# Graph convolution, then an edge-message layer, on 6250 nodes

A Trainium2 kernel in Tile, and a series of changes to it. Each change is traced through the code, then its result is given.

The kernel first counts node degrees, splits the normalised node table into bf16 terms and builds bit codes and keys for the edges. Under `tc.If(is_bad < 1)`, a loop over 196 quads makes adjacency blocks with one-hot matmuls, and `apply` and `reduce` turn them into sums for one column of 128 nodes at a time. Each finished group of columns goes through `node_steps`, a generator whose pieces `run_nodes` files as events one or two quads later, for bias, Gelu, residual, layer norm and the projection to `table1`. Inside `tc.manual_schedule`, PE, DVE, Activation and SP work in the order in which the code issues, while Tile supplies the semaphores and hands out slots. A general branch does the same work with gathers, and later blocks compute the edge messages and the node update.

## The inputs

The reference program's inputs, by name, type and shape:

~~~text
x: float32 [6250, 64]
src: int32 [200000]
dst: int32 [200000]
edge_attr_64: float32 [200000, 64]
L0_gnn_W: float32 [64, 64]
L0_gnn_b: float32 [64]
L1_gnn_msg_W1: float32 [192, 64]
L1_gnn_msg_b1: float32 [64]
L1_gnn_msg_W2: float32 [64, 64]
L1_gnn_msg_b2: float32 [64]
L1_gnn_upd_W1: float32 [128, 64]
L1_gnn_upd_b1: float32 [64]
L1_gnn_upd_W2: float32 [64, 64]
L1_gnn_upd_b2: float32 [64]
~~~

## The kernel

This version passes the check below. Parts that the changes do not touch are left out, as marked.

~~~python
from contextlib import ExitStack
import concourse.bass as bass
import concourse.tile as tile
from concourse import bass_isa, mybir
from concourse.bass import ds
from concourse.masks import make_identity
from concourse._compat import with_exitstack
F32 = mybir.dt.float32
BF16 = mybir.dt.bfloat16
F16 = mybir.dt.float16
I32 = mybir.dt.int32
AF = mybir.ActivationFunctionType
ALU = mybir.AluOpType
AX = mybir.AxisListType
PSUM = bass.MemoryType.PSUM
DRAM = bass.MemoryType.DRAM
DVE = mybir.EngineType.DVE
P = 128
J = 8
CE = P * J
RP, RB, RI = 125, 16, 100
RW = 7
G = 4
GS = 192
NS = 22
SJ = 28
SE = P * SJ
CAP = 120
RW_ = 72
# ... lines 30 to 48 left out
):
    nc = tc.nc
    N, D = x.shape
    (E,) = src.shape
    NQ = N // P
    LAST = N - NQ * P
    Q = NQ + 1
    NP = (Q + 1) * P
    C = -(-E // CE)
    TAIL = E - CE
    DONE = ((C - 1) * CE - TAIL) // J
    assert 0 < LAST < P and E > CE and ((C - 1) * CE - TAIL) % J == 0
    EB = NS * SE
    CD = -(-(E - EB) // CE)
    DDONE = (EB + (CD - 1) * CE - TAIL) // J
    assert EB < TAIL and (EB + (CD - 1) * CE - TAIL) % J == 0
    assert RP * RB * RI == E
    NB = -(-(Q * P // G) // P)
    PW = P // (2 * G)
    KA, KB = Q * G, Q * 2 * G
    EPS = 1e-5
    NG = 7
    STEPS = NG + 2
    groups = [(q, min(4, Q - q)) for q in range(0, Q, 4)]
    def reach(e):
        return e * N // E - 48
# ... lines 75 to 93 left out
    const = ctx.enter_context(tc.tile_pool(name="const", bufs=1))
    dram = ctx.enter_context(tc.tile_pool(name="dram", bufs=1, space=DRAM))
    def edges(v, c0, c1, e0=0):
        return v[e0 + c0 * CE : e0 + c1 * CE].rearrange("(c p j) -> p c j", p=P, j=J)
    def tail(v):
        return v[TAIL:E].rearrange("(p j) -> p j", j=J)
    keep = tc.tile_pool(name="keep", bufs=1)
    kp = keep.__enter__()
    count_pool = tc.tile_pool(name="cnt", bufs=1)
    cp = count_pool.__enter__()
    dstr = cp.tile([RP, RB, RI], I32, name="dstr")
    nc.sync.dma_start(dstr, dst.rearrange("(p b i) -> p b i", b=RB, i=RI))
    xs = const.tile([P, Q, D], F32, name="xs")
# ... lines 107 to 109 left out
    w0_sb = const.tile([D, D], F32, name="w0_sb")
    nc.sync.dma_start(w0_sb, w0)
    b0_sb = const.tile([P, D], F32, name="b0_sb")
    nc.sync.dma_start(b0_sb, b0[None, :].to_broadcast([P, D]))
    w1a = const.tile([D, D], F32, name="w1a")
    nc.sync.dma_start(w1a, mw1[:D])
    srcd = const.tile([P, CD, J], I32, name="srcd")
    nc.scalar.dma_start(srcd[:, : CD - 1, :], edges(src, 0, CD - 1, EB))
    nc.scalar.dma_start(srcd[:, CD - 1, :], tail(src))
    def with_bias(name, w, b):
        t = const.tile([D + 1, D], F32, name=name)
        nc.sync.dma_start(t[:D], w)
        nc.sync.dma_start(t[D : D + 1], b[None, :])
        return t
# ... lines 124 to 126 left out
    w1e = const.tile([P, 2 * D], F32, name="w1e")
# ... lines 128 to 130 left out
    u1 = const.tile([D, 2, D], F32, name="u1")
    nc.sync.dma_start(u1, uw1.rearrange("(h p) d -> p h d", p=D))
    ub1_sb = const.tile([D, 1], F32, name="ub1_sb")
    nc.sync.dma_start(ub1_sb, ub1[:, None])
    ident = const.tile([P, P], F32, name="ident")
    make_identity(nc, ident)
    ident_h = const.tile([P, P], F16, name="ident_h")
    nc.vector.tensor_copy(ident_h, ident)
    iota = const.tile([P, P], F32, name="iota")
    nc.gpsimd.iota(iota, pattern=[[1, P]], base=0, channel_multiplier=0,
                   allow_small_or_imprecise_dtypes=True)
    iota_h = const.tile([P, P], BF16, name="iota_h")
    nc.vector.tensor_copy(iota_h, iota)
    ident_b = const.tile([P, P], BF16, name="ident_b")
    nc.vector.tensor_copy(ident_b, ident)
    iota_k = const.tile([P, KB], F16, name="iota_k")
    nc.gpsimd.iota(iota_k, pattern=[[1, KB]], base=1, channel_multiplier=0,
                   allow_small_or_imprecise_dtypes=True)
    eps_sb = const.tile([P, 1], F32, name="eps_sb")
    nc.vector.memset(eps_sb, EPS)
    ones = const.tile([P, P], F32, name="ones")
    nc.vector.memset(ones, 1.0)
    w2u = const.tile([D + 1, D], F32, name="w2u")
    with tc.tile_pool(name="wu", bufs=1) as pool, tc.tile_pool(name="wu_ps", bufs=1, space=PSUM) as psum:
        pw = psum.tile([D, D + 1], F32, name="pw")
        nc.tensor.transpose(pw, w2, ident[: D + 1, : D + 1])
        w2t = pool.tile([D, D + 1], F32, name="w2t")
        nc.scalar.copy(w2t, pw)
        pu = psum.tile([D + 1, D], F32, name="pu")
        nc.tensor.matmul(pu, w2t, u1[:, 0, :], start=True, stop=True)
        nc.scalar.copy(w2u, pu)
    def layernorm_relu(pool, v, h, n):
        mean = pool.tile([P, n], F32, name="mean")
        nc.vector.tensor_reduce(mean, v, AX.X, ALU.add)
        nc.vector.tensor_scalar(mean, mean, 1.0 / D, None, op0=ALU.mult)
        xc = pool.tile([P, n, D], F32, name="xc")
        nc.vector.tensor_tensor(xc, v, mean[:, :, None].to_broadcast([P, n, D]), ALU.subtract)
        nc.scalar.activation(h, xc, AF.Square)
        var = pool.tile([P, n], F32, name="var")
        nc.vector.tensor_reduce(var, h, AX.X, ALU.add)
        std = pool.tile([P, n], F32, name="std")
        nc.scalar.activation(std, var, AF.Sqrt, bias=eps_sb, scale=1.0 / D)
        rstd = pool.tile([P, n], F32, name="rstd")
        nc.vector.reciprocal(rstd, std)
        nc.vector.scalar_tensor_tensor(h, xc, 0.0, rstd[:, :, None].to_broadcast([P, n, D]),
                                       op0=ALU.max, op1=ALU.mult)
    def bank(psum, bufs=3):
        return psum.tile([P, 512], F32, name="bank", bufs=bufs)
    def feature_major(psum, h, q0, n, bufs=3):
        for i, (q, k) in enumerate(blocks(4, n)):
            pt = bank(psum, bufs)[:D].rearrange("d (q p) -> d q p", q=4)
            for j in range(k):
                nc.tensor.transpose(pt[:, j, :], h[:, q + j, :], ident)
            (nc.vector.tensor_copy if i % 2 else nc.scalar.copy)(
                hT[:D, (q0 + q) * P : (q0 + q + k) * P],
                pt[:, :k, :].rearrange("d q p -> d (q p)"))
    def blocks(step, end=Q):
        return [(q, min(step, end - q)) for q in range(0, end, step)]
    xh = kp.tile([P, Q, D], F32, name="xh")
    dis = const.tile([P, Q], F32, name="dis")
    x1 = xs
    hT = const.tile([D + 1, NP], F32, name="hT")
    nc.gpsimd.memset(hT[:D, Q * P :], 0.0)
    nc.gpsimd.memset(hT[D : D + 1, :], 1.0)
    table0 = dram.tile([Q * P, D], F32, name="table0")
    table1 = dram.tile([Q * P, D], F32, name="table1")
    sorted_ = [dram.tile([CAP * Q + SE, RW_], F32, name=f"sorted{s}") for s in range(NS)]
    zero = kp.tile([P, 7 * RW_], F32, name="zero")
    nc.gpsimd.memset(zero, 0.0)
    def clear(s, b):
        if s < NS:
            nc.sync.dma_start(
                sorted_[s][: CAP * Q].rearrange("(r b h) d -> r b (h d)", b=Q // 7, h=7)[:, b],
                zero[:CAP])
# ... lines 205 to 207 left out
    def set_dis(pool, pdeg):
        deg = pool.tile([P, Q], F32, name="deg1")
        nc.vector.tensor_scalar(deg, pdeg, 1.0, None, op0=ALU.add)
        nc.scalar.activation(deg, deg, AF.Sqrt)
        nc.vector.reciprocal(dis, deg)
    def set_gs(psum, gs):
        for q, n in blocks(8):
            ph = psum.tile([P, 8, D], F32, name="ph", bufs=2)
            for i in range(n):
                nc.tensor.matmul(ph[:, i, :], hT[:D, (q + i) * P : (q + i + 1) * P], w0_sb,
                                 start=True, stop=True)
            nc.vector.tensor_tensor(gs[:, q : q + n, :], ph[:, :n, :],
                                    dis[:, q : q + n, None].to_broadcast([P, n, D]), ALU.mult)
    def node_steps(pool, psum, agg, q0, n):
        s = slice(q0, q0 + n)
        t = pool.tile([P, 7, D], F32, name="t")[:, :n]
        nc.vector.tensor_mul(t, agg, dis[:, s, None].to_broadcast([P, n, D]))
        nc.vector.tensor_add(t, t, b0_sb[:, None, :].to_broadcast([P, n, D]))
        yield "act"
        nc.scalar.activation(t, t, AF.Gelu)
        yield "dve"
        v = x1[:, s]
        nc.vector.tensor_add(v, xh[:, s], t)
        h = pool.tile([P, 7, D], F32, name="h1")[:, :n]
        mean = pool.tile([P, 7], F32, name="mean")[:, :n]
        nc.vector.tensor_reduce(mean, v, AX.X, ALU.add)
        nc.vector.tensor_scalar(mean, mean, 1.0 / D, None, op0=ALU.mult)
        xc = pool.tile([P, 7, D], F32, name="xc")[:, :n]
        nc.vector.tensor_tensor(xc, v, mean[:, :, None].to_broadcast([P, n, D]), ALU.subtract)
        yield "act"
        nc.scalar.activation(h, xc, AF.Square)
        yield "dve"
        var = pool.tile([P, 7], F32, name="var")[:, :n]
        nc.vector.tensor_reduce(var, h, AX.X, ALU.add)
        yield "act"
        std = pool.tile([P, 7], F32, name="std")[:, :n]
        nc.scalar.activation(std, var, AF.Sqrt, bias=eps_sb, scale=1.0 / D)
        yield "dve"
        rstd = pool.tile([P, 7], F32, name="rstd")[:, :n]
        nc.vector.reciprocal(rstd, std)
        nc.vector.scalar_tensor_tensor(h, xc, 0.0, rstd[:, :, None].to_broadcast([P, n, D]),
                                       op0=ALU.max, op1=ALU.mult)
        for q, k in blocks(4, n):
            yield "pe"
            pt = bank(psum)[:D].rearrange("d (q p) -> d q p", q=4)
            for i in range(k):
                nc.tensor.transpose(pt[:, i, :], h[:, q + i, :], ident)
            yield "act"
            nc.scalar.copy(hT[:D, (q0 + q) * P : (q0 + q + k) * P],
                           pt[:, :k, :].rearrange("d q p -> d (q p)"))
        yield "pe"
        pn = bank(psum)[:, : n * D].rearrange("p (q d) -> p q d", d=D)
        for i in range(n):
            nc.tensor.matmul(pn[:, i, :], hT[:D, (q0 + i) * P : (q0 + i + 1) * P], w1a,
                             start=True, stop=True)
        yield "act"
        a = pool.tile([P, 7, D], F32, name="a1")[:, :n]
        nc.scalar.copy(a, pn)
        nc.sync.dma_start(table1[q0 * P : (q0 + n) * P, :].rearrange("(q p) d -> p q d", p=P), a)
    key_a = kp.tile([P, NB * P], F32, name="key_a")
    key_b = kp.tile([P, NB * P // 2], F32, name="key_b")
    KS = 8
    CS = 2 * GS
    bits_d = [dram.tile([4, PW, KS, CS], BF16, name=f"bits{b}") for b in range(NB)]
    table = kp.tile([P, PW, P], BF16, name="table")
    hs = kp.tile([P, Q, 3, D], BF16, name="hs")
    bad_i = kp.tile([1, 1], I32, name="bad_i")
    upper_b = kp.tile([P, P], BF16, name="upper_b")
    with tc.tile_pool(name="tb", bufs=1) as tb:
        ti = tb.tile([P, 4], I32, name="ti")
# ... lines 278 to 280 left out
        tf = tb.tile([P, 3], F32, name="tf")
        nc.vector.tensor_copy(tf[:, :2], ti[:, 1:3])
        nc.vector.tensor_scalar(tf[:, 2:], tf[:, :1], float(KS - 1), None, op0=ALU.is_equal)
        num = tb.tile([P, P], I32, name="num")
        nc.gpsimd.iota(num, pattern=[[1, P]], base=0, channel_multiplier=0)
        nbit = tb.tile([P, KS, P], I32, name="nbit")
        for k in range(KS - 1):
            nc.vector.tensor_scalar(nbit[:, k, :], num, k, 1, op0=ALU.arith_shift_right,
                                    op1=ALU.bitwise_and)
        nc.vector.tensor_tensor(nbit[:, KS - 1, :], num, ti[:, 1:2].to_broadcast([P, P]),
                                ALU.arith_shift_right)
        nc.vector.tensor_scalar(nbit[:, KS - 1, :], nbit[:, KS - 1, :], 1, None,
                                op0=ALU.bitwise_and)
        own = tb.tile([P, 2, P], F32, name="own")
# ... lines 295 to 302 left out
        pair = tb.tile([P, PW], F32, name="pair")
        nc.vector.tensor_scalar(pair, iota[:, :PW], tf[:, 1:2], None, op0=ALU.is_equal)
        nc.vector.tensor_tensor(table, own[:, :1, :].to_broadcast([P, PW, P]),
                                pair[:, :, None].to_broadcast([P, PW, P]), ALU.mult)
    degs = kp.tile([P, Q], F32, name="degs")
    miss = kp.tile([P, 2], F32, name="miss")
    with tc.tile_pool(name="oh", bufs=3) as oh, tc.tile_pool(name="d_ps", bufs=1, space=PSUM) as psum:
        rel = cp.tile([P, RB, RI], BF16, name="rel")
        nc.vector.memset(rel, -1.0)
        basef = cp.tile([P, RB], F32, name="basef")
        nc.vector.memset(basef, float(NP))
        nc.vector.tensor_copy(basef[:RP], dstr[:, :, 0])
        relf = cp.tile([RP, RB, RI], F32, name="relf")
        nc.vector.tensor_tensor(relf, dstr, basef[:RP, :, None].to_broadcast([RP, RB, RI]),
                                ALU.subtract)
        nc.vector.tensor_scalar(rel[:RP], relf, -1.0, float(RW), op0=ALU.max, op1=ALU.min)
        cnt = cp.tile([P, RW, RB], F32, name="cnt")
        for k in range(RW):
            eq = oh.tile([P, RB, RI], BF16, name="eq")
            nc.vector.tensor_scalar(eq, rel, float(k), None, op0=ALU.is_equal)
            half = oh.tile([P, RB, RI // 2], BF16, name="half")
            nc.vector.tensor_add(half, eq[:, :, : RI // 2], eq[:, :, RI // 2 :])
            nc.vector.tensor_reduce(cnt[:, k, :], half, AX.X, ALU.add)
        nodei = cp.tile([P, RW, RB], I32, name="nodei")
        for k in range(RW):
            nc.vector.tensor_scalar(nodei[:, k], basef, float(k), None, op0=ALU.add)
        ti = cp.tile([P, RW, RB], I32, name="ti")
        nhi = cp.tile([P, RW, RB], F32, name="nhi")
        nlo = cp.tile([P, RW, RB], F32, name="nlo")
# ... lines 332 to 335 left out
        pdeg = psum.tile([P, Q], F32, name="pdeg")
        n_items = RW * RB
        for c in range(n_items):
            k, b = divmod(c, RB)
            ol = oh.tile([P, P], BF16, name="ol")
            oq = oh.tile([P, Q], BF16, name="oq")
# ... lines 342 to 346 left out
        out_of = cp.tile([P, 2], F32, name="out_of")
# ... lines 348 to 355 left out
    with tc.tile_pool(name="pre", bufs=1) as pre, tc.tile_pool(name="oh", bufs=2) as oh, \
         tc.tile_pool(name="pre_ps", bufs=1, space=PSUM) as psum:
        set_dis(pre, degs)
        upper = pre.tile([P, P], F32, name="upper")
# ... lines 360 to 362 left out
        pst = psum.tile([P, Q], F32, name="pst", bufs=1)
        nc.tensor.matmul(pst, upper, degs, start=True, stop=True)
        pto = psum.tile([P, Q], F32, name="pto", bufs=1)
        nc.tensor.matmul(pto, ones, degs, start=True, stop=True)
        tot = pre.tile([P, Q], F32, name="tot")
        nc.vector.tensor_copy(tot, pto)
        upto = pre.tile([P, Q], F32, name="upto")
        nc.vector.tensor_tensor_scan(upto, ones[:, :Q], tot, 0.0, op0=ALU.mult, op1=ALU.add)
        start = pre.tile([P, 4 * NB], F32, name="start")
# ... lines 372 to 374 left out
        dpad = pre.tile([P, 4 * NB], F32, name="dpad")
        nc.vector.memset(dpad, 0.0)
        nc.vector.tensor_copy(dpad[:, :Q], degs)
        pick = pre.tile([P, 2, P // G], F32, name="pick")
# ... lines 379 to 384 left out
        pgr = psum.tile([P, 2, NB], F32, name="pgr", bufs=1)
# ... lines 386 to 389 left out
        gstart = pre.tile([P, NB], I32, name="gstart")
        nc.vector.tensor_scalar(gstart, pgr[:, 0, :], float(E - GS), None, op0=ALU.min)
        gcount = pre.tile([P, NB], F32, name="gcount")
        nc.vector.tensor_copy(gcount, pgr[:, 1, :])
        gsrc = pre.tile([P, NB, GS], I32, name="gsrc")
        gdst = pre.tile([P, NB, GS], I32, name="gdst")
# ... lines 396 to 400 left out
        h0 = pre.tile([P, Q, D], F32, name="h0")
# ... lines 402 to 404 left out
        gs = pre.tile([P, Q, D], F32, name="gs")
        set_gs(psum, gs)
        rest = pre.tile([P, Q, D], F32, name="xc")
# ... lines 408 to 411 left out
        gbase_i = pre.tile([P, NB], I32, name="gbase_i")
        nc.gpsimd.iota(gbase_i, pattern=[[G * P, NB]], base=0, channel_multiplier=G)
        gbase = pre.tile([P, NB], F32, name="gbase")
        nc.vector.tensor_copy(gbase, gbase_i)
        odd_i = pre.tile([P, 1], I32, name="odd_i")
        nc.vector.tensor_scalar(odd_i, gbase_i[:, :1], G, None, op0=ALU.bitwise_and)
        odd = pre.tile([P, 1], F32, name="odd")
        nc.vector.tensor_copy(odd, odd_i)
        found = pre.tile([P, NB], F32, name="found")
        lows = []
        for i in range(2):
            t = pre.tile([P, 2, KS, GS], BF16, name=f"lows{i}")
            nc.gpsimd.memset(t[:, :, KS - 1, :], 1.0)
            lows.append(t)
        for b0_, n in blocks(2, NB):
            s = slice(b0_, b0_ + n)
            d4 = oh.tile([P, 2, GS], F32, name="d4", bufs=2)
            nc.vector.tensor_tensor(d4[:, :n], gdst[:, s], gbase[:, s, None].to_broadcast([P, n, GS]),
                                    ALU.subtract)
            ok = oh.tile([P, 2, GS], F32, name="ok", bufs=2)
# ... lines 432 to 435 left out
            hi = oh.tile([P, 2, GS], I32, name="hi", bufs=2)
            nc.vector.tensor_scalar(hi[:, :n], gsrc[:, s], 7, None, op0=ALU.arith_shift_right)
            lo = lows[b0_ // 2 % 2]
            li = oh.tile([P, 2, KS - 1, GS], I32, name="li", bufs=1)
# ... lines 440 to 449 left out
            ka = oh.tile([P, 2, P], F32, name="ka", bufs=2)
            nc.vector.scalar_tensor_tensor(ka[:, :n], hi[:, :n, :P], float(G), d4[:, :n, :P],
                                           op0=ALU.mult, op1=ALU.add)
            kb = oh.tile([P, 2, GS - P], F32, name="kb", bufs=2)
# ... lines 454 to 456 left out
            kt = oh.tile([P, 2, 2, P], F16, name="kt", bufs=2)
# ... lines 458 to 463 left out
            for i, to in enumerate((key_a, key_b)):
                pk = psum.tile([P, 2, P], F16, name="pk")
# ... lines 466 to 478 left out
        pbad = psum.tile([1, 2], F32, name="pst", bufs=1)
        nc.tensor.matmul(pbad, ones[:, :1], miss, start=True, stop=True)
        bad = pre.tile([1, 1], F32, name="bad")
        nc.vector.tensor_reduce(bad, pbad, AX.X, ALU.add)
        nc.vector.tensor_scalar(bad_i, bad, 0.0, None, op0=ALU.is_gt)
    sel = const.tile([P, CD, J], F32, name="sel")
    nsel = const.tile([P, CD], F32, name="nsel")
    ends = const.tile([P, 2, CD], F32, name="ends")
    at_i = const.tile([1, NS + CD], I32, name="at_i")
    more_i = const.tile([1, 1], I32, name="more_i")
    nc.vector.memset(more_i, 1)
    flag = kp.tile([P, NS + 1], F32, name="flag")
    bits = kp.tile([P, NS, SJ, 2], I32, name="bits")
    hib = kp.tile([P, NS, SJ], BF16, name="hib")
    with tc.tile_pool(name="win", bufs=1) as win, \
         tc.tile_pool(name="win_ps", bufs=1, space=PSUM) as psum:
        dstd = win.tile([P, CD, J], I32, name="dstd")
        nc.sync.dma_start(dstd[:, : CD - 1, :], edges(dst, 0, CD - 1, EB))
        nc.sync.dma_start(dstd[:, CD - 1, :], tail(dst))
        dstb = win.tile([P, NS, SJ], I32, name="dstb")
        srcb = win.tile([P, NS, SJ], I32, name="srcb")
        nc.sync.dma_start(dstb, dst[:EB].rearrange("(s p j) -> p s j", p=P, j=SJ))
        nc.scalar.dma_start(srcb, src[:EB].rearrange("(s p j) -> p s j", p=P, j=SJ))
        top = win.tile([P, P], F32, name="top")
        nc.gpsimd.memset(top, 0.0)
        nc.gpsimd.memset(top[:1], 1.0)
        lead = win.tile([P, NS + CD], F32, name="lead")
        nc.vector.tensor_copy(lead[:, :NS], dstb[:, :, 0])
        nc.vector.tensor_copy(lead[:, NS:], dstd[:, :, 0])
        pbase = psum.tile([P, NS + CD], F32, name="pbase")
        nc.tensor.matmul(pbase, top, lead, start=True, stop=True)
        base = win.tile([P, NS + CD], F32, name="base")
        nc.vector.tensor_copy(base, pbase)
        nc.vector.tensor_scalar(at_i, base[:1], float(NP - P), 0.0, op0=ALU.min, op1=ALU.max)
        off = win.tile([P, CD, J], F32, name="off")
        nc.vector.tensor_tensor(off, dstd, base[:, NS:, None].to_broadcast([P, CD, J]), ALU.subtract)
        offb = win.tile([P, NS, SJ], F32, name="offb")
# ... lines 516 to 520 left out
        third = win.tile([P, CD, J], BF16, name="third")
        nc.vector.tensor_tensor(third, off, last, ALU.not_equal)
        nc.vector.tensor_mul(third, third, sel)
        more = win.tile([P, 6], F32, name="more")
        want = win.tile([P, NS + CD], F32, name="want")
# ... lines 526 to 546 left out
    class General:
        def __init__(self, pool):
            self.dsti = pool.tile([P, C, J], I32, name="dsti", bufs=1)
            self.srci = pool.tile([P, C, J], I32, name="srci", bufs=1)
# ... lines 551 to 554 left out
            self.dstf = pool.tile([P, C, J], F32, name="dstf", bufs=1)
            self.rel = pool.tile([P, C, J], F32, name="rel", bufs=1)
            self.at = pool.tile([P, C], F32, name="at", bufs=1)
            self.at_i = pool.tile([1, C], I32, name="at_ig", bufs=1)
            with tc.tile_pool(name="gw", bufs=1) as win:
                nc.vector.tensor_copy(self.dstf, self.dsti)
                least = win.tile([P, C], F32, name="least")
                most = win.tile([P, C], F32, name="most")
                nc.vector.tensor_reduce(least, self.dstf, AX.X, ALU.min, negate=True)
                nc.vector.tensor_reduce(most, self.dstf, AX.X, ALU.max)
                nleast = win.tile([P, C], F32, name="nleast")
                amost = win.tile([P, C], F32, name="amost")
# ... lines 567 to 569 left out
                span = win.tile([P, C], F32, name="span")
                nc.vector.tensor_add(span, amost, nleast)
                widest = win.tile([1, 1], I32, name="widest")
                nc.vector.tensor_reduce(widest, span[:1], AX.X, ALU.max)
                quot = win.tile([1, 1], I32, name="quot")
                nc.vector.tensor_scalar(quot, widest, 7, None, op0=ALU.arith_shift_right)
                passes_sb = pool.tile([1, 1], I32, name="passes_sb", bufs=1)
# ... lines 577 to 582 left out
        def windows(self):
            nc.vector.tensor_tensor(self.rel, self.dstf,
                                    self.at[:, :, None].to_broadcast([P, C, J]), ALU.subtract)
            nc.vector.tensor_scalar(self.at_i, self.at[:1], float(NP - P), 0.0, op0=ALU.min,
                                    op1=ALU.max)
        def next_windows(self):
            nc.vector.tensor_scalar(self.at, self.at, float(P), None, op0=ALU.add)
    def window_of(at_i, c):
        return nc.values_load(at_i[0:1, c : c + 1], engines=[DVE], min_val=0, max_val=NP - P,
                              skip_runtime_bounds_check_because="it is clamped to this range")
    def one_hot(pool, c, rel):
        m = pool.tile([P, J, P], F32, name="m", bufs=3)
        for j in range(J):
            nc.vector.tensor_scalar(m[:, j, :], iota, rel[:, c, j : j + 1], None, op0=ALU.is_equal)
        return m
    def gather(pool, c, srci, table, bufs=4):
        g = pool.tile([P, J, D], F32, name="g", bufs=bufs)
        for j in range(J):
            nc.gpsimd.indirect_dma_start(
                out=g[:, j, :], out_offset=None, in_=table[:, :],
                in_offset=bass.IndirectOffsetOnAxis(ap=srci[:, c, j : j + 1], axis=0))
        return g
    def section_events(pool, psum, at, pace, placed):
        qs = pool.tile([P, Q, SJ], BF16, name="qs", bufs=1)
        nc.vector.tensor_copy(qs, iota_h[:, :Q, None].to_broadcast([P, Q, SJ]))
        run = pool.tile([P, Q, SJ + 1], BF16, name="run", bufs=1)
        nc.gpsimd.memset(run, 1.0)
        nc.gpsimd.memset(run[:, :, 0], 0.0)
        shift = pool.tile([P, 7], I32, name="shift", bufs=1)
        nc.gpsimd.iota(shift, pattern=[[1, 7]], base=0, channel_multiplier=0)
        spare = pool.tile([P, SJ], F32, name="spare", bufs=1)
        nc.gpsimd.iota(spare, pattern=[[P, SJ]], base=CAP * Q, channel_multiplier=1,
                       allow_small_or_imprecise_dtypes=True)
        class Section:
            def __init__(self, s):
                self.s = s
                self.done = []
                self.edges = {}
            def mark(self):
                self.has = pool.tile([P, Q, SJ + 1], BF16, name="has", bufs=1)
                nc.vector.tensor_tensor(self.has[:, :, 1:],
                                        hib[:, self.s, None, :].to_broadcast([P, Q, SJ]), qs,
                                        ALU.is_equal)
            def before(self):
                self.pr = bank(psum)[:, :Q]
                for j in range(SJ):
                    nc.tensor.matmul(self.pr, upper_b, self.has[:, :, 1 + j], start=(j == 0),
                                     stop=(j == SJ - 1))
            def carry(self):
                nc.scalar.copy(self.has[:, :, 0], self.pr)
            def scan(self):
                self.upto = pool.tile([P, Q, SJ + 1], BF16, name="upto", bufs=1)
                nc.vector.tensor_tensor_scan(self.upto.rearrange("p q j -> p (q j)"),
                                             run.rearrange("p q j -> p (q j)"),
                                             self.has.rearrange("p q j -> p (q j)"), 0.0,
                                             op0=ALU.mult, op1=ALU.add)
            def place(self):
                s, upto = self.s, self.upto
                nc.vector.tensor_mul(upto[:, :, 1:], upto[:, :, 1:], self.has[:, :, 1:])
                place = pool.tile([P, SJ], F32, name="place")
# ... lines 643 to 647 left out
                self.to = pool.tile([P, SJ], I32, name="to", bufs=3)
                nc.vector.scalar_tensor_tensor(self.to, place, float(-Q), spare, op0=ALU.add,
                                               op1=ALU.min)
            def codes(self):
                s = self.s
                self.rows = pool.tile([P, SJ, RW_], F32, name="rows", bufs=3)
                bit = pool.tile([P, SJ * 2, 7], I32, name="bit", bufs=1)
# ... lines 655 to 662 left out
            def load(self, j0, n):
                own = edge_attr[self.s * SE : (self.s + 1) * SE].rearrange("(p j) d -> p j d", j=SJ)
                ea = pool.tile([P, J, D], F32, name="ea", bufs=3)
                nc.sync.dma_start(ea[:, :n], own[:, j0 : j0 + n])
                self.edges[j0] = ea
            def turn(self, j0, n):
                ea = self.edges[j0]
                self.pe = bank(psum).rearrange("p (k e) -> p k e", k=4)
                for k in range(n // 2):
                    nc.tensor.transpose(
                        self.pe[:, k, :],
                        ea[:, 2 * k : 2 * k + 2, :].rearrange("p j d -> p (j d)"), ident)
            def turned(self, j0, n):
                self.eT = pool.tile([P, 4, P], F32, name="eT")
                nc.scalar.copy(self.eT[:, : n // 2], self.pe[:, : n // 2])
            def term(self, j0, n):
                self.py = bank(psum).rearrange("p (j d) -> p j d", j=J)
                for k in range(n // 2):
                    nc.tensor.matmul(self.py[:, 2 * k : 2 * k + 2, :].rearrange("p j d -> p (j d)"),
                                     self.eT[:, k, :], w1e, start=True, stop=True)
            def put(self, j0, n):
                nc.scalar.copy(self.rows[:, j0 : j0 + n, :D], self.py[:, :n])
                for j in range(j0, j0 + n):
                    put = nc.gpsimd.indirect_dma_start(
                        out=sorted_[self.s][:, :], in_=self.rows[:, j, :], in_offset=None,
                        out_offset=bass.IndirectOffsetOnAxis(ap=self.to[:, j : j + 1], axis=0)).ins
                    for other in self.done:
                        tc.declare_no_dep(put, other, reason="their rows are distinct")
                    self.done.append(put)
                placed.extend(self.done[-n:])
        for s in range(NS):
# ... lines 694 to 701 left out
            for b in range(Q // 7):
                at(n0 + b, "sp", lambda s=s, b=b: clear(s + 2, b))
            for j0, n in blocks(J, SJ):
                m = n0 + 3 + j0 * pace / SJ
                for d, engine, f in ((-4, "sp", o.load), (0, "pe", o.turn), (1, "act", o.turned),
# ... lines 707 to 710 left out
    with tc.If(is_bad < 1) as branch:
        with tc.tile_pool(name="cw", bufs=2) as cw, tc.tile_pool(name="cn", bufs=1) as cn, \
             tc.tile_pool(name="c_ps", bufs=2, space=PSUM) as psum:
            NW = 7
            six = cw.tile([P, 1], F32, name="six", bufs=1)
            nc.vector.memset(six, -6.0)
            small = psum.tile([P, 512], F32, name="small", bufs=1)
            QP = 4
            NQD = PW // QP
            def low_bits(n, e, ol):
                w, q = divmod(n, NQD)
                pl = bank(psum)
                nc.tensor.matmul(pl, cbs[w][:, e * P : (e + 1) * P],
                                 table[:, q * QP : (q + 1) * QP, :].rearrange("p i n -> p (i n)"),
                                 start=True, stop=True)
                nc.scalar.activation(ol[:, e].rearrange("p i n -> p (i n)"), pl, AF.Relu, bias=six)
            def count(n, i, a, ol):
                w, q = divmod(n, NQD)
                pc = psum.tile([P, 2, 512], F32, name="pc")
                for u in range(2):
                    pr = w * PW + q * QP + i + u
                    for e in range(3):
                        key, col, m, name = ((key_a, 2 * pr + e, KA, "cka") if e < 2 else
                                             (key_b, pr, KB, "ckb"))
                        ok = cw.tile([P, m], BF16, name=name, bufs=12 if e < 2 else 6)
                        nc.vector.tensor_scalar(ok, iota_k[:, :m], key[:, col : col + 1], None,
                                                op0=ALU.is_equal)
                        to = pc[:, u, :KB]
                        if e < 2:
                            to = to.rearrange("p (h t) -> p h t", t=2 * G)
                            to = to[:, :, e * G : (e + 1) * G]
                        nc.tensor.matmul(to, ol[:, e, i + u, :], ok, start=(e == 0), stop=(e == 2),
                                         skip_group_check=True)
                c = (q * QP + i) * 2 * G
                def out_(copy):
                    copy(a[:, :, c : c + 4 * G].rearrange("p h (u t) -> p u h t", u=2),
                         pc[:, :, :KB].rearrange("p u (h t) -> p u h t", t=2 * G))
                if q == NQD - 1 and i:
                    at(n + 1, "dve", lambda: out_(nc.vector.tensor_copy))
                else:
                    out_(nc.scalar.copy)
            def apply(w, part):
                pg = small[:, w % 2 * 3 * D : (w % 2 + 1) * 3 * D]
                if part == 0:
                    nc.tensor.matmul(pg, ident_b, hs[:, w].rearrange("p k d -> p (k d)"),
                                     start=True, stop=False, skip_group_check=True)
                for h in range(part * Q // NQD, (part + 1) * Q // NQD):
                    nc.tensor.matmul(pg, as_[w][:, h, :], hs[:, h].rearrange("p k d -> p (k d)"),
                                     start=False, stop=(h == Q - 1), skip_group_check=True)
            node_groups = blocks(NW, 42) + [(42, 4), (46, 3)]
            assert sum(node_groups[-1]) == Q
            aggs = {}
            def reduce(w):
                q0, n = [g for g in node_groups if g[0] <= w][-1]
                if w == q0:
                    aggs[q0] = cn.tile([P, NW, D], F32, name="agg")
                pg = small[:, w % 2 * 3 * D : (w % 2 + 1) * 3 * D]
                nc.vector.tensor_reduce(aggs[q0][:, w - q0, :],
                                        pg.rearrange("p (k d) -> p d k", k=3), AX.X, ALU.add)
                if w == q0 + n - 1:
                    run_nodes(node_steps(cn, psum, aggs[q0][:, :n], q0, n))
            def run_nodes(steps):
                engine = next(steps, None)
                if engine is not None:
                    at(here[0] + (2 if engine == "dve" else 1), engine, lambda: run_nodes(steps))
            here, events = [0], {}
            def at(n, engine, f):
                events.setdefault((int(n), engine), []).append(f)
            def do(engine):
                for f in events.pop((here[0], engine), []):
                    f()
            assert Q % NW == 0
            NQUADS = Q * NQD
            put, cbs, as_, ols = [], {}, {}, {}
            def load_bits(w):
                cbs[w] = cw.tile([P, CS], BF16, name="cb", bufs=3)
                nc.sync.dma_start(cbs[w], bits_d[w // 4][w % 4].rearrange("i k s -> (i k) s"))
            def new_low_bits(n):
                ols[n] = cw.tile([P, 3, QP, P], BF16, name="cl", bufs=3)
            with tc.manual_schedule(engines={mybir.EngineType.PE, DVE, mybir.EngineType.Activation,
                                             mybir.EngineType.SP}):
                section_events(cw, psum, at, (NQUADS - 10) / NS, put)
                load_bits(0)
                new_low_bits(0)
                for e in range(3):
                    low_bits(0, e, ols[0])
                while here[0] < NQUADS + 1 or events:
                    n = here[0]
                    w, q = divmod(n, NQD)
                    if q == 0 and w + 1 < Q:
                        load_bits(w + 1)
                    do("sp")
                    do("act")
                    if n + 1 < NQUADS:
                        new_low_bits(n + 1)
                        low_bits(n + 1, 0, ols[n + 1])
                        low_bits(n + 1, 1, ols[n + 1])
                    if n < NQUADS:
                        if q == 0:
                            as_[w] = cw.tile([P, Q, P], BF16, name="a")
                        count(n, 0, as_[w], ols[n])
                    do("dve")
                    if n + 1 < NQUADS:
                        low_bits(n + 1, 2, ols[n + 1])
                    if n < NQUADS:
                        count(n, QP // 2, as_[w], ols.pop(n))
                    if 0 < w and n <= NQUADS:
# ... lines 818 to 822 left out
                    here[0] += 1
                    assert here[0] < NQUADS + 60
            seen = cn.tile([1, RW_], F32, name="seen")
            fence = nc.sync.dma_start(seen, sorted_[NS - 1][:1, :]).ins
            for i in put:
                tc.add_manual_dep(
# ... lines 829 to 831 left out
            over = cn.tile([P, NS + 1], F32, name="over")
            nc.vector.tensor_scalar(over[:, :NS], flag[:, :NS], float(CAP), None, op0=ALU.is_gt)
            nc.vector.tensor_copy(over[:, NS:], flag[:, NS:])
            some = cn.tile([P, 2], F32, name="some")
# ... lines 836 to 838 left out
    with branch.Else():
        with tc.tile_pool(name="gen", bufs=1) as gen:
            all_ = General(gen)
            dsti = all_.dsti
            acc = gen.tile([D, NP], F32, name="acc0")
            nc.gpsimd.memset(acc, 0.0)
            with tc.tile_pool(name="gen_oh", bufs=3) as oh, \
                 tc.tile_pool(name="gen_ps", bufs=2, space=PSUM) as psum:
                ti = oh.tile([P, C, J], I32, name="ti", bufs=1)
                hi = oh.tile([P, C, J], F32, name="hi", bufs=1)
                lo = oh.tile([P, C, J], F32, name="lo", bufs=1)
# ... lines 850 to 853 left out
                pdeg = psum.tile([P, Q], F32, name="pdeg", bufs=1)
                for c in range(C):
                    ol = oh.tile([P, J, P], BF16, name="ol")
                    oq = oh.tile([P, J, Q], BF16, name="oq")
# ... lines 858 to 862 left out
                    for j in range(J):
                        nc.tensor.matmul(pdeg, ol[:, j, :], oq[:, j, :], start=(c == 0 and j == 0),
                                         stop=(c == C - 1 and j == J - 1))
                set_dis(gen, pdeg)
                gs = gen.tile([P, Q, D], F32, name="gs")
                set_gs(psum, gs)
                for q, n in blocks(8):
                    nc.sync.dma_start(
                        table0[q * P : (q + n) * P, :].rearrange("(q p) d -> p q d", p=P),
                        gs[:, q : q + n, :])
            with tc.tile_pool(name="e0", bufs=1) as pool, \
                 tc.tile_pool(name="e0_ps", bufs=3, space=PSUM) as psum:
                with tc.For_i(0, all_.passes, 1):
                    all_.windows()
                    for c in range(C):
# ... lines 878 to 880 left out
                        pa = psum.tile([D, P], F32, name="pa")
# ... lines 882 to 886 left out
            with tc.tile_pool(name="mid", bufs=2) as mid, \
                 tc.tile_pool(name="mid_ps", bufs=2, space=PSUM) as psum:
                for q, n in blocks(7):
                    pm = psum.tile([P, 7, D], F32, name="pm")
                    for i in range(n):
                        nc.tensor.transpose(pm[:, i, :], acc[:, (q + i) * P : (q + i + 1) * P],
                                            ident[:D, :D])
                    sums = mid.tile([P, 7, D], F32, name="sums")[:, :n]
                    nc.vector.tensor_add(sums, pm[:, :n], gs[:, q : q + n])
                    for _ in node_steps(mid, psum, sums, q, n):
                        pass
    keep.__exit__(None, None, None)
    late = ctx.enter_context(tc.tile_pool(name="late", bufs=1))
    acc = late.tile([D + 1, NP], F32, name="acc")
    nc.gpsimd.memset(acc, 0.0)
    def end_groups(pool, slot):
        uts = []
        for i in range(2):
            t = pool.tile([D + 1, 4 * P], F32, name=f"ut{i}", bufs=1)
            nc.gpsimd.memset(t[D : D + 1, :], 1.0)
            uts.append(t)
        for q, n in groups:
# ... lines 909 to 918 left out
            o = pool.tile([P, 4, D], F32, name="o")
# ... lines 920 to 929 left out
    with tc.If(is_more < 1) as rows:
        with tc.tile_pool(name="r1", bufs=2) as pool, \
             tc.tile_pool(name="r1_ps", bufs=1, space=PSUM) as psum:
            NSUM = 3
            sums = []
            for i in range(NSUM):
                t = pool.tile([P, 2, D + 1], F32, name=f"sums{i}", bufs=1)
                nc.gpsimd.memset(t[:, 0, D : D + 1], float(J))
                sums.append(t)
            def slot():
                return psum.tile([P, 512], F32, name="pl", bufs=2)
            def chunk_rows(c):
                e0 = min(EB + c * CE, TAIL)
                return edge_attr[e0 : e0 + CE].rearrange("(p j) d -> p j d", j=J)
            def front(c):
                ea = pool.tile([P, J, D], F32, name="ea", bufs=3)
# ... lines 946 to 948 left out
                hw = pool.tile([D + 1, P], F32, name="hw")
                nc.vector.tensor_copy(hw, hT[:, ds(w, P)])
                m = pool.tile([P, 2, P], F32, name="m", bufs=3)
# ... lines 952 to 955 left out
                pe = psum.tile([P, J // 2, P], F32, name="pe")
# ... lines 957 to 960 left out
                eT = pool.tile([P, J // 2, P], F32, name="eT")
                nc.scalar.copy(eT, pe)
                mix = psum.tile([P, 512], F32, name="mix")
                pm = mix[:, : 2 * P].rearrange("p (i m) -> p i m", i=2)
                pb = mix[:, 2 * P : 2 * P + D]
                pt = mix[:, 2 * P + D : 2 * P + 3 * D].rearrange("p (i d) -> p i d", i=2)
                for i in range(2):
                    nc.tensor.transpose(pm[:, i, :], m[:, i, :], ident)
                mT = pool.tile([P, 2, P], F32, name="mT")
                nc.scalar.copy(mT, pm)
                nc.tensor.matmul(pb, hw, w1b, start=True, stop=True)
                bw = pool.tile([P, D], F32, name="bw")
                nc.scalar.copy(bw, pb)
                pp = psum.tile([P, J, D], F32, name="pp")
# ... lines 975 to 979 left out
                z = pool.tile([P, J, D], F32, name="z")
                nc.vector.tensor_tensor(z, sel[:, c, :, None].to_broadcast([P, J, D]),
                                        pt[:, None, 1, :].to_broadcast([P, J, D]), ALU.mult)
                nc.vector.tensor_tensor(z, z, pt[:, None, 0, :].to_broadcast([P, J, D]), ALU.add)
                nc.vector.tensor_add(z, z, pp)
                nc.vector.tensor_add(z, z, g)
                h = pool.tile([P, 2, J, D], F32, name="h")
# ... lines 987 to 995 left out
            def back(s, m, w):
                pa = slot()[: D + 1, :P]
                for i in range(2):
                    nc.tensor.matmul(pa, s[:, i, :], m[:, i, :], start=(i == 0), stop=(i == 1))
                nc.vector.tensor_add(acc[:, ds(w, P)], acc[:, ds(w, P)], pa)
# ... lines 1001 to 1010 left out
            ts = pool.tile([P, Q, 3, D], BF16, name="ts", bufs=1)
            def in_terms(to, v, rest):
                nc.scalar.copy(to[0], v)
                nc.vector.tensor_sub(rest, v, to[0])
                nc.scalar.copy(to[1], rest)
                nc.vector.tensor_sub(to[2], rest, to[1])
            def split_table():
                for q, n in blocks(7):
                    v = pool.tile([P, 7, D], F32, name="tv", bufs=1)
                    nc.sync.dma_start(
                        v, table1[q * P : (q + n) * P, :].rearrange("(q p) d -> p q d", p=P))
                    rest = pool.tile([P, 7, D], F32, name="tr", bufs=1)
                    in_terms([ts[:, q : q + n, i] for i in range(3)], v, rest)
            NT = 14 * NG
            code = pool.tile([NT, 14, P], BF16, name="code", bufs=1)
            def set_code():
                with tc.tile_pool(name="cd", bufs=1) as cd:
                    r = cd.tile([NT, 3], I32, name="r")
# ... lines 1029 to 1034 left out
                    which = cd.tile([NT, 1], F32, name="which")
                    nc.vector.tensor_copy(which, r[:, 1:2])
                    n = cd.tile([NT, P], I32, name="n")
# ... lines 1038 to 1041 left out
                    one = cd.tile([NT, P], F32, name="one")
                    nc.vector.tensor_scalar(one, n, 2.0, -1.0, op0=ALU.mult, op1=ALU.add)
                    mine = cd.tile([NT, 14], F32, name="mine")
# ... lines 1045 to 1047 left out
            six = pool.tile([P, 1], F32, name="six", bufs=1)
            nc.vector.memset(six, -6.0)
            iota_1 = pool.tile([P, P], F32, name="iota_1", bufs=1)
            nc.vector.tensor_scalar(iota_1, iota, 1.0, None, op0=ALU.add)
            NH = 3
            hid = []
            for i in range(NH):
                t = pool.tile([P, NG, D + 1], F32, name=f"hid{i}", bufs=1)
                nc.gpsimd.memset(t[:, :, D : D + 1], 1.0)
                hid.append(t)
            def load(s, es, b):
                nc.sync.dma_start(
                    es[:, 7 * b : 7 * b + 7, :].rearrange("r h d -> r (h d)"),
                    sorted_[s][: CAP * Q].rearrange("(r b h) d -> r b (h d)", b=Q // 7, h=7)[:, b])
            def sections():
                after = pool.tile([CAP, Q, RW_], F32, name="es")
                for b in range(Q // 7):
                    load(0, after, b)
                for s in range(NS):
                    es = after
                    w = window_of(at_i, s)
                    hw = pool.tile([D + 1, P], F32, name="hw")
                    nc.vector.tensor_copy(hw, hT[:, ds(w, P)])
                    duo = psum.tile([P, 2048], mybir.dt.uint8, name="duo")
                    pc = duo[:NT, : 2 * NG * CAP].bitcast(BF16).rearrange("p (g e) -> p g e", g=NG)
                    pa = duo[:, 2048 - 4 * (D + 1) :].bitcast(F32)
                    cv = pool.tile([CAP, Q, 14], BF16, name="cv", bufs=1)
# ... lines 1075 to 1080 left out
                    ct = pool.tile([NT, NG, CAP], BF16, name="ct")
# ... lines 1082 to 1084 left out
                    bs = pool.tile([P, 3, D], BF16, name="bs")
                    rest = pool.tile([P, D], F32, name="br")
                    in_terms([bs[:, i] for i in range(3)], pb, rest)
                    yield
                    if s + 1 < NS:
                        after = pool.tile([CAP, Q, RW_], F32, name="es")
                    for k in range(NG):
                        if s + 1 < NS:
                            load(s + 1, after, k)
                        oh = pool.tile([P, 2, NG, CAP], BF16, name="oh")
# ... lines 1095 to 1103 left out
                        z = pool.tile([P, NG, D], F32, name="zs")
                        for g0, n in blocks(4, NG):
                            pz = psum.tile([P, 4, 2, D], F32, name="pz", bufs=2)
# ... lines 1107 to 1120 left out
                        m = pool.tile([P, NG, P], F32, name="ms")
# ... lines 1122 to 1131 left out
                    sa = pool.tile([P, D + 1], F32, name="sa")
# ... lines 1133 to 1144 left out
    with rows.Else():
        def edge_rows(c):
            e0 = min(c * CE, TAIL)
            return edge_attr[e0 : e0 + CE].rearrange("(p j) d -> p j d", j=J)
        with tc.tile_pool(name="e1", bufs=2) as pool, \
             tc.tile_pool(name="e1_ps", bufs=1, space=PSUM) as psum:
            NH = 3
            hid = []
            for i in range(NH):
                t = pool.tile([P, J, D + 1], F32, name=f"hid{i}", bufs=1)
# ... lines 1155 to 1157 left out
            def front(c):
                ea = pool.tile([P, J, D], F32, name="ea", bufs=4)
# ... lines 1160 to 1163 left out
                hw = pool.tile([D + 1, P], F32, name="hw")
                nc.vector.tensor_copy(hw, hT[:, ds(w, P)])
                pe = psum.tile([P, J // 2, P], F32, name="pe")
# ... lines 1167 to 1169 left out
                eT = pool.tile([P, J // 2, P], F32, name="eT")
                nc.scalar.copy(eT, pe)
                mT = pool.tile([P, J, P], F32, name="mT")
                for k in range(2):
                    pm = psum.tile([P, 4, P], F32, name="pm", bufs=2)
# ... lines 1175 to 1180 left out
                pb = psum.tile([P, D], F32, name="pb")
                nc.tensor.matmul(pb, hw, w1b, start=True, stop=True)
                bw = pool.tile([P, D], F32, name="bw")
                nc.scalar.copy(bw, pb)
                pp = psum.tile([P, J, D], F32, name="pp", bufs=2)
# ... lines 1186 to 1192 left out
                z = pool.tile([P, J, D], F32, name="z")
# ... lines 1194 to 1197 left out
            def back(h, m, w):
                pa = psum.tile([D + 1, P], F32, name="pa", bufs=2)
                for j in range(J):
                    nc.tensor.matmul(pa, h[:, j, :], m[:, j, :], start=(j == 0), stop=(j == J - 1))
                nc.vector.tensor_add(acc[:, ds(w, P)], acc[:, ds(w, P)], pa)
# ... lines 1203 to 1211 left out
        with tc.tile_pool(name="end", bufs=2) as pool, \
             tc.tile_pool(name="end_ps", bufs=4, space=PSUM) as psum:
            for _ in end_groups(pool, lambda: psum.tile([P, 512], F32, name="pl")):
                pass
_INS = ['x', 'src', 'dst', 'edge_attr_64', 'L0_gnn_W', 'L0_gnn_b', 'L1_gnn_msg_W1', 'L1_gnn_msg_b1',
        'L1_gnn_msg_W2', 'L1_gnn_msg_b2', 'L1_gnn_upd_W1', 'L1_gnn_upd_b1', 'L1_gnn_upd_W2',
        'L1_gnn_upd_b2']
_OUTS = [((6250, 64), 'float32')]
def kernel(**inputs):
# ... lines 1221 to 1227 left out
    for name in _INS:
        a = _np.ascontiguousarray(inputs[name])
        arrays[f"in_{name}_dram"] = a
        args.append(nc.dram_tensor(f"in_{name}_dram", a.shape, _mybir.dt.from_np(a.dtype), kind="ExternalInput").ap())
    for i, (shape, dtype) in enumerate(_OUTS):
        dt = _mybir.dt.from_np(_np.dtype(dtype))
        args.append(nc.dram_tensor(f"out_{i}_dram", shape, dt, kind="ExternalOutput").ap())
# ... lines 1235 to 1240 left out
~~~

## The check

Each version is built for the chip and then run in the instruction-level simulator with its race detector on. The run must end, and the outputs must be finite and agree with the reference within bounds. A version can fail by a data race (a PSUM bank conflict among them), a semaphore race, a deadlock, NaN or inf, wrong values, a read of memory that it has not written, or a refusal by the build. The simulator fills memory that was never written with NaN and refuses most reads of bytes that still belong to an earlier tile. Tile gives a tile its slot at its first write; tiles of one tag take their slots in the order in which the code first writes them, while other ready work may be reordered; a deadlock over slots is found when the kernel is built.

## Change 1, to the kernel above

~~~diff
--- before.py
+++ after.py
@@ -261,7 +261,7 @@
             nc.tensor.matmul(pn[:, i, :], hT[:D, (q0 + i) * P : (q0 + i + 1) * P], w1a,
                              start=True, stop=True)
         yield "act"
-        a = pool.tile([P, 7, D], F32, name="a1")[:, :n]
+        a = t
         nc.scalar.copy(a, pn)
         nc.sync.dma_start(table1[q0 * P : (q0 + n) * P, :].rearrange("(q p) d -> p q d", p=P), a)
     key_a = kp.tile([P, NB * P], F32, name="key_a")
@@ -814,7 +814,7 @@
                         low_bits(n + 1, 2, ols[n + 1])
                     if n < NQUADS:
                         count(n, QP // 2, as_[w], ols.pop(n))
-                    if 0 < w and n <= NQUADS:
+                    if 0 < w <= Q:
                         for part in range(NQD) if w == Q else [q]:
                             apply(w - 1, part)
                         if w == Q or q == NQD - 1:
~~~

The change reuses `t` for the result staged to `table1` in place of the `a1` tile, and guards the `apply` and `reduce` step with `0 < w <= Q`. Two things are to be checked: whether the step for `w == Q` runs `reduce(Q - 1)` only once, and whether the slot of `t` frees before the next group's first write without needing work queued behind it.

`PW` is 16, so `NQD` is 4 and `NQUADS` is 196. At n = 196, `divmod` gives w = 49 = `Q`; n = 197 to 199 give 49 too, and the loop continues while `events` holds anything. `reduce(48)` therefore starts again at n = 198, so the first place does not hold.

Tag `t` has one slot in `cn`. With `a = t` it stays held through `nc.scalar.copy(a, pn)` and the DMA to `table1`. Group (42, 4) starts in `reduce(45)` at n = 188. Its events, 2 steps on for "dve" and 1 otherwise, fall at 189, 191, 192, 194, 195, 197, 198, 199, 200 and 201; the last is that copy.

Group (46, 3) starts at n = 197, where `tensor_mul` first writes its `t` on DVE and waits for the slot. Its Gelu stands at n = 198 in Activation's fixed order and waits for that `tensor_mul`. The copy at 201 stands behind the Gelu, and the slot waits for the copy. This circle closes at n = 197, one step before the repeated `reduce(48)` is reached.

Verdict: it deadlocks.

Result: the version deadlocked.

~~~text
DeadlockException: Deadlock detected!
Tile t_18543 (needed by I-18544, InstTensorTensor from kernel.py::224) is waiting for a slot of tag 't' (without tag= or offset=, a tile's tag is its name) of pool 'cn' (bufs=1); all of that tag's slots are held by t_17990.
If the tiles on a line above must be live at the same time, raise bufs= for their tag or give some of them another tag.
  line 1235, in kernel: with _tile.TileContext(nc) as tc:
~~~

## Change 2, to the kernel above

~~~diff
--- before.py
+++ after.py
@@ -218,10 +218,9 @@
                                  start=True, stop=True)
             nc.vector.tensor_tensor(gs[:, q : q + n, :], ph[:, :n, :],
                                     dis[:, q : q + n, None].to_broadcast([P, n, D]), ALU.mult)
-    def node_steps(pool, psum, agg, q0, n):
+    def node_steps(pool, psum, t, q0, n):
         s = slice(q0, q0 + n)
-        t = pool.tile([P, 7, D], F32, name="t")[:, :n]
-        nc.vector.tensor_mul(t, agg, dis[:, s, None].to_broadcast([P, n, D]))
+        nc.vector.tensor_mul(t, t, dis[:, s, None].to_broadcast([P, n, D]))
         nc.vector.tensor_add(t, t, b0_sb[:, None, :].to_broadcast([P, n, D]))
         yield "act"
         nc.scalar.activation(t, t, AF.Gelu)
~~~

The change drops the separate `t` tile of `node_steps` and runs its scaling, bias and Gelu in place on the tile the caller passes. Two things are to be checked: whether the single `agg` slot is released before `reduce` first writes the next group's tile, in the fixed engine order, and whether no caller needs the values of `aggs[q0]` or `sums` after `node_steps` overwrites them.

`agg` has one slot in `cn`, and its last reader is now `nc.vector.tensor_add(v, xh[:, s], t)`. If a group's last `reduce` is issued at step n, the Gelu is filed for "act" at n + 1 and this add for "dve" at n + 3. The next group's first `reduce` comes one column later, `NQD` = 4 steps on: group (42, 4) starts at 188, its add stands at 191, and `reduce(46)` writes the new `agg` at 192. On DVE the add stands ahead of that write, and it waits for the Gelu of step 189, whose inputs DVE issued at 188. Nothing behind the write is needed for the release. With `n <= NQUADS`, `reduce(48)` runs once, at 197, and no group follows.

`aggs[q0]` is filled by one `tensor_reduce` per column and passed on after the last of them; the next group stores a new tile. `sums` is made afresh on each pass, filled by `tensor_add` and then only handed over. Scaling, bias and Gelu use the same view as input and output, element for element, so each reads its value before replacing it.

Verdict: it passes the check.

Result: the version passed the check.

## Change 3, to the kernel above

~~~diff
--- before.py
+++ after.py
@@ -757,7 +757,7 @@
                 for h in range(part * Q // NQD, (part + 1) * Q // NQD):
                     nc.tensor.matmul(pg, as_[w][:, h, :], hs[:, h].rearrange("p k d -> p (k d)"),
                                      start=False, stop=(h == Q - 1), skip_group_check=True)
-            node_groups = blocks(NW, 42) + [(42, 4), (46, 3)]
+            node_groups = blocks(NW, 42) + [(42, 5), (47, 2)]
             assert sum(node_groups[-1]) == Q
             aggs = {}
             def reduce(w):
@@ -814,7 +814,7 @@
                         low_bits(n + 1, 2, ols[n + 1])
                     if n < NQUADS:
                         count(n, QP // 2, as_[w], ols.pop(n))
-                    if 0 < w and n <= NQUADS:
+                    if 0 < w <= Q:
                         for part in range(NQD) if w == Q else [q]:
                             apply(w - 1, part)
                         if w == Q or q == NQD - 1:
~~~

The change splits the last seven node columns as five and two, and guards the `apply` and `reduce` step with `0 < w <= Q`. Two things are to be checked: whether the group at 42 finishes with single-buffered tiles such as `xc` before the group at 47 first writes them, in the fixed engine order, and whether `reduce(Q - 1)` starts `node_steps` only once.

Group (42, 5) starts in `reduce(46)`, at n = 47 · 4 + 3 + 1 = 192. Its "dve" events fall at 195, 198 and 201; `xc` is written at 195 and last read by `scalar_tensor_tensor` at 201. Group (47, 2) starts in `reduce(48)` at n = 197, so its first "dve" event, which writes `xc`, stands at 200. `xc` has one slot in `cn`, and its release at 201 stands behind that write on DVE. This place fails.

n = 196 to 199 all give w = 49 = `Q`, and `events` keeps the loop going, so `0 < w <= Q` calls `reduce(48)` again at n = 198. There w equals `q0 + n - 1` = 48 once more, and a second `node_steps` starts. Its `tensor_mul` first writes a new `t` at 198 while the only `t` slot is held by the tile of 197.

That tile is released by `nc.vector.tensor_add(v, xh[:, s], t)`, filed for 200 on the same DVE. The write at 198 waits for the add, and the add stands behind the write in fixed order. Step 198 precedes 200, so this circle is met before the one over `xc`.

Verdict: it deadlocks.

Result: the version deadlocked.

~~~text
DeadlockException: Deadlock detected!
Tile t_18599 (needed by I-18600, InstTensorTensor from kernel.py::224) is waiting for a slot of tag 't' (without tag= or offset=, a tile's tag is its name) of pool 'cn' (bufs=1); all of that tag's slots are held by t_18542.
If the tiles on a line above must be live at the same time, raise bufs= for their tag or give some of them another tag.
  line 1235, in kernel: with _tile.TileContext(nc) as tc:
~~~
